# A change to a kernel

A Trainium2 kernel in Tile. Each change is traced through the code before it is run; then its result is given, and at the end why.

## The inputs

From the reference program:

~~~python
kernel_name = 'mk_flamingo_gated_d1_seqx_r4_439fe1'
~~~

The reference program's inputs, by name, type and shape:

~~~text
x: float32 [8, 256, 512]
ctx_2048: float32 [8, 256, 512]
g_xattn: float32 [1]
g_ffn: float32 [1]
L0_xattn_Wq: float32 [1024, 512]
L0_xattn_Wk: float32 [512, 128]
L0_xattn_Wv: float32 [512, 128]
L0_xattn_Wsk: float32 [512, 128]
L0_xattn_Wsv: float32 [512, 128]
L0_xattn_Wo: float32 [512, 512]
L0_ffn_w_router: float32 [512, 128]
L0_ffn_w_gate: float32 [512, 2048]
L0_ffn_w_up: float32 [512, 2048]
L0_ffn_w_down: float32 [256, 512]
L0_ffn_amplitudes: float32 [128, 8, 2]
L0_ffn_expert_scale: float32 [128]
L0_ffn_shared_w_gate: float32 [512, 512]
L0_ffn_shared_w_up: float32 [512, 512]
L0_ffn_shared_w_down: float32 [512, 512]
~~~

## The kernel

This version passes the check below.

~~~python
from contextlib import ExitStack
from itertools import chain
import concourse.bass as bass
import concourse.tile as tile
from concourse import mybir
from concourse._compat import with_exitstack
from concourse.masks import make_identity
F32 = mybir.dt.float32
I32 = mybir.dt.int32
AF = mybir.ActivationFunctionType
ALU = mybir.AluOpType
AX = mybir.AxisListType
P = 128
B, T, HID = 8, 256, 512
NT = T // P
NC = HID // P
H, HK, D = 32, 8, 16
G = H // HK
NPAIR = HK // 2
Q = 32
NB = T // Q
NW = 3
WIN = 64
COLS = NW * 2 * Q
NK, I = 8, 256
NK2 = NK // 2
E, TOPK = 128, 4
SI = 512
NSI = SI // P
LN_EPS, EPS = 1e-5, 1e-8
MASKED = 1e32
@with_exitstack
def gated_block(
    ctx: ExitStack,
    tc: tile.TileContext,
    x: bass.AP,
    context_t: bass.AP,
    g_xattn: bass.AP,
    g_ffn: bass.AP,
    wq: bass.AP,
    wk: bass.AP,
    wv: bass.AP,
    wsk: bass.AP,
    wsv: bass.AP,
    wo: bass.AP,
    w_router: bass.AP,
    w_gate: bass.AP,
    w_up: bass.AP,
    w_down: bass.AP,
    amplitudes: bass.AP,
    expert_scale: bass.AP,
    sw_gate: bass.AP,
    sw_up: bass.AP,
    sw_down: bass.AP,
    out: bass.AP,
):
    nc = tc.nc
    const = ctx.enter_context(tc.tile_pool(name="const", bufs=1))
    one = ctx.enter_context(tc.tile_pool(name="one", bufs=1))
    two = ctx.enter_context(tc.tile_pool(name="two", bufs=2))
    three = ctx.enter_context(tc.tile_pool(name="three", bufs=3))
    small = ctx.enter_context(tc.tile_pool(name="small", bufs=4))
    PS = bass.MemoryType.PSUM
    ps_sc = ctx.enter_context(tc.tile_pool(name="ps_sc", bufs=4, space=PS))
    ps_pj = ctx.enter_context(tc.tile_pool(name="ps_pj", bufs=1, space=PS))
    ps_tl = ctx.enter_context(tc.tile_pool(name="ps_tl", bufs=1, space=PS))
    ps_gu = ctx.enter_context(tc.tile_pool(name="ps_gu", bufs=2, space=PS))
    loaded = {}
    def load(b):
        xt = three.tile([P, NT, HID], F32, tag="x", name=f"x_{b}")
        ctT = two.tile([P, NC, T], F32, tag="ctT", name=f"ctT_{b}")
        nc.sync.dma_start(xt, x[b].rearrange("(t p) d -> p t d", p=P))
        nc.sync.dma_start(ctT, context_t[b].rearrange("(c p) t -> p c t", p=P))
        loaded[b] = xt, ctT
    def weight(src, rows, cols, name, eng):
        t = const.tile([P, rows // P, cols], F32, tag=name, name=name)
        eng.dma_start(t, src.rearrange("(c p) n -> p c n", p=P))
        return t
    load(0)
    wsk_sb = weight(wsk, HID, HK * D, "wsk", nc.scalar)
    wk_sb = weight(wk, HID, HK * D, "wk", nc.scalar)
    wq_sb = const.tile([P, 2 * NC, HID], F32, tag="wq", name="wq")
    for half, eng in enumerate((nc.scalar, nc.sync)):
        eng.dma_start(
            wq_sb[:, half * NC : (half + 1) * NC, :],
            wq[half * HID : (half + 1) * HID].rearrange("(c p) n -> p c n", p=P),
        )
    wsv_sb = weight(wsv, HID, HK * D, "wsv", nc.scalar)
    wv_sb = weight(wv, HID, HK * D, "wv", nc.sync)
    load(1)
    ident = const.tile([P, P], F32, tag="ident", name="ident")
    make_identity(nc, ident)
    neghalf = const.tile([P, NT], F32, tag="neghalf", name="neghalf")
    nc.gpsimd.memset(neghalf, -0.5)
    def norm(xt, tiles, name):
        n = len(tiles)
        stats = small.tile([P, NT, 6], F32, tag="stats", name=f"st_{name}")
        mv = small.tile([P, NT, 2], F32, tag="mv", name=f"mv_{name}")
        for j, t in enumerate(tiles):
            nc.vector.bn_stats(stats[:, j, :], xt[:, t, :])
            nc.vector.bn_aggr(mv[:, j, :], stats[:, j, :])
        veps = small.tile([P, NT], F32, tag="veps", name=f"ve_{name}")
        nc.vector.tensor_scalar(veps[:, :n], mv[:, :n, 1], LN_EPS, None, op0=ALU.add)
        rstd = small.tile([P, NT], F32, tag="rstd", name=f"rs_{name}")
        nc.gpsimd.tensor_tensor(rstd[:, :n], veps[:, :n], neghalf[:, :n], ALU.pow)
        def normed():
            xns = []
            for j, t in enumerate(tiles):
                xn = two.tile([P, HID], F32, tag="xn", name=f"xn_{name}_{t}")
                nc.vector.tensor_scalar(
                    xn, xt[:, t, :], mv[:, j, 0:1], rstd[:, j : j + 1],
                    op0=ALU.subtract, op1=ALU.mult,
                )
                xns.append(xn)
            return xns
        return normed
    def transposed(dst, src, t, name, bank):
        pt = bank([P, NC, P], f"tr_{name}_{t}")
        for c in range(NC):
            nc.tensor.transpose(pt[:, c, :], src[:, c * P : (c + 1) * P], ident)
        return lambda: nc.scalar.copy(dst[:, :, t * P : (t + 1) * P], pt)
    first_normed = norm(loaded[0][0], range(NT), "a0")()
    rows_i = const.tile([P, 1], I32, tag="rows_i", name="rows_i")
    nc.gpsimd.iota(rows_i, pattern=[[0, 1]], base=0, channel_multiplier=1)
    odd_i = const.tile([P, 1], I32, tag="odd_i", name="odd_i")
    nc.vector.tensor_scalar(
        odd_i, rows_i, D, D.bit_length() - 1, op0=ALU.bitwise_and, op1=ALU.logical_shift_right
    )
    kmask = const.tile([P, 2], F32, tag="kmask", name="kmask")
    nc.vector.tensor_copy(kmask[:, 1:2], odd_i)
    nc.vector.tensor_scalar(
        kmask[:, 0:1], kmask[:, 1:2], -1.0, 1.0, op0=ALU.mult, op1=ALU.add
    )
    dist = const.tile([P, NW * Q], F32, tag="dist", name="dist")
    slope = const.tile([P, 1], F32, tag="slope", name="slope")
    for g in range(G):
        d = dist[g * Q : (g + 1) * Q, :]
        nc.gpsimd.iota(
            d, pattern=[[-1, NW * Q]], base=WIN, channel_multiplier=1,
            allow_small_or_imprecise_dtypes=True,
        )
        nc.gpsimd.affine_select(
            out=d, in_=d, compare_op=ALU.is_ge, fill=MASKED, base=WIN,
            pattern=[[-1, NW * Q]], channel_multiplier=1,
        )
        nc.gpsimd.affine_select(
            out=d, in_=d, compare_op=ALU.is_ge, fill=MASKED, base=-1,
            pattern=[[1, NW * Q]], channel_multiplier=-1,
        )
        nc.gpsimd.memset(slope[g * Q : (g + 1) * Q, :], 2.0 ** (-8.0 * g / H))
    nbias = const.tile([P, HK, NW, 2, Q], F32, tag="nbias", name="nbias")
    for kv in range(HK):
        for s in range(2):
            nc.gpsimd.tensor_scalar(
                nbias[:, kv, :, s, :], dist.rearrange("p (w k) -> p w k", k=Q),
                slope, 2.0 ** (-8.0 * G * kv / H), op0=ALU.mult, op1=ALU.mult,
            )
    vpad = const.tile([P, NT * 2, (2 * HK + 1) * D], F32, tag="vpad", name="vpad")
    nc.gpsimd.memset(vpad.rearrange("p a n -> p (a n)"), 0.0)
    vbd = const.tile([P, P // Q, NT * 2, HK, 2 * D], F32, tag="vbd", name="vbd")
    gates = const.tile([P, 2], F32, tag="gates", name="gates")
    tg = const.tile([P, 2], F32, tag="tg", name="tg")
    wo_sb = const.tile([P, 2, 2, HID], F32, tag="wo", name="wo")
    mix = const.tile([E, NK], F32, tag="mix", name="mix")
    later = {}
    def other_weights():
        nc.sync.dma_start(gates[:, 0:1], g_xattn.partition_broadcast(P))
        nc.sync.dma_start(gates[:, 1:2], g_ffn.partition_broadcast(P))
        wo_v = wo.rearrange("(c kg r) n -> c r kg n", c=4, kg=4)
        for c in range(4):
            nc.sync.dma_start(
                wo_sb[c * 32 : (c + 1) * 32].rearrange("r kh gp n -> r (kh gp) n"), wo_v[c]
            )
        amp = const.tile([E, NK, 2], F32, tag="amp", name="amp")
        nc.sync.dma_start(amp, amplitudes)
        escale = const.tile([E, 1], F32, tag="escale", name="escale")
        nc.sync.dma_start(escale, expert_scale.rearrange("(e o) -> e o", o=1))
        later["wr"] = weight(w_router, HID, E, "wr", nc.sync)
        load_gu(0)
        load_gu(1)
        later["wd"] = weight(w_down, I, HID, "wd", nc.sync)
        later["sd"] = weight(sw_down, SI, HID, "sd", nc.sync)
        return amp, escale
    def coefficients(amp, escale):
        nc.scalar.activation(tg, gates, AF.Tanh)
        psq = const.tile([E, NK, 2], F32, tag="psq", name="psq")
        nc.gpsimd.tensor_tensor(psq, amp, amp, ALU.mult)
        nc.gpsimd.tensor_tensor(mix, psq[:, :, 0], psq[:, :, 1], ALU.add)
        msum = const.tile([E, 1], F32, tag="msum", name="msum")
        nc.vector.tensor_reduce(msum, mix, AX.X, ALU.add)
        nc.vector.tensor_scalar(msum, msum, EPS, None, op0=ALU.add)
        mrec = const.tile([E, 1], F32, tag="mrec", name="mrec")
        nc.vector.reciprocal(mrec, msum)
        nc.vector.tensor_scalar(mix, mix, mrec, escale, op0=ALU.mult, op1=ALU.mult)
        nc.vector.tensor_scalar(mix, mix, 0.5, None, op0=ALU.mult)
    wgu = {}
    PIECES = NK2 + 1
    def load_gu(i):
        if i >= B * PIECES:
            return
        k2 = i % PIECES
        for name, routed, shared in (("wg", w_gate, sw_gate), ("wu", w_up, sw_up)):
            t = two.tile([P, NC, 2 * I], F32, tag=name, name=f"{name}_{i}")
            src = routed[:, k2 * 2 * I : (k2 + 1) * 2 * I] if k2 < NK2 else shared
            nc.sync.dma_start(t, src.rearrange("(c p) n -> p c n", p=P))
            wgu[name, i] = t
    AFTER, BEFORE = 2.5, 2.0
    projected = {}
    def project(b):
        def bank(shape, name):
            pool, tag = (ps_gu, "gu") if b < 2 else (ps_pj, "pj")
            return pool.tile(shape, F32, tag=tag, name=name)
        if b > 1:
            load(b)
            yield 14.0
        xt, ctT = loaded[b]
        if b == 0:
            xns = first_normed
        else:
            normed = norm(xt, range(NT), f"a{b}")
            yield 3.0
            xns = normed()
            yield 3.0
        xnT = two.tile([P, NC, T], F32, tag="xo", name=f"xnT_{b}")
        for t in range(NT):
            evict = transposed(xnT, xns[t], t, f"x{b}", bank)
            yield AFTER
            evict()
            yield BEFORE
        kT = two.tile([P, 2, NB, 2, Q], F32, tag="kT", name=f"kT_{b}")
        pk = bank([P, 2, T], f"pk_{b}")
        for s, (w_sb, src) in enumerate(((wsk_sb, ctT), (wk_sb, xnT))):
            for c in range(NC):
                nc.tensor.matmul(
                    pk[:, s, :], lhsT=w_sb[:, c, :], rhs=src[:, c, :],
                    start=(c == 0), stop=(c == NC - 1),
                )
            yield AFTER
        for par in range(2):
            for s in range(2):
                nc.scalar.activation(
                    kT[:, par, :, s, :], pk[:, s, :].rearrange("p (b k) -> p b k", k=Q),
                    AF.Copy, scale=kmask[:, par : par + 1],
                )
        yield BEFORE
        qT = two.tile([P, NB, G, Q], F32, tag="qT", name=f"qT_{b}")
        for g in range(G):
            pq = bank([P, T], f"pq_{b}_{g}")
            for c in range(2 * NC):
                nc.tensor.matmul(
                    pq, lhsT=wq_sb[:, c, g * P : (g + 1) * P],
                    rhs=(ctT if c < NC else xnT)[:, c % NC, :],
                    start=(c == 0), stop=(c == 2 * NC - 1),
                )
                if c % NC == NC - 1:
                    yield AFTER
            nc.scalar.activation(
                qT[:, :, g, :], pq.rearrange("p (b q) -> p b q", q=Q), AF.Copy, scale=-0.25
            )
            yield BEFORE
        projected[b] = kT, qT
        pv = bank([P, NT, 2, HK * D], f"pv_{b}")
        for t in range(NT):
            for s, (w_sb, src) in enumerate(((wsv_sb, ctT), (wv_sb, xnT))):
                for c in range(NC):
                    nc.tensor.matmul(
                        pv[:, t, s, :], lhsT=src[:, c, t * P : (t + 1) * P], rhs=w_sb[:, c, :],
                        start=(c == 0), stop=(c == NC - 1),
                    )
            yield AFTER
        nc.scalar.copy(
            vpad[:, :, D:].rearrange("p a (k r) -> p a k r", r=2 * D)[:, :, :, :D],
            pv.rearrange("p t s (k d) -> p (t s) k d", d=D),
        )
        yield BEFORE
    def attention(b):
        kT, qT = projected.pop(b)
        oT = two.tile([P, 2, 2, T], F32, tag="xo", name=f"oT_{b}")
        groups = [
            (par, qb)
            for t in range(NT)
            for par in range(2)
            for qb in range(t * NB // NT, (t + 1) * NB // NT, 2)
        ]
        def first_col(qb):
            return max(0, NW - 1 - qb) * 2 * Q
        def score(i):
            par, qb0 = groups[i]
            scs = [
                ps_sc.tile([P, 2 * COLS + 2 * Q], F32, tag="sc", name=f"sc_{b}_{i}_{p}")
                for p in range(NPAIR)
            ]
            for j in range(2):
                qb = qb0 + j
                first = max(0, qb - NW + 1)
                for p in range(NPAIR):
                    rows = slice(32 * p, 32 * (p + 1))
                    nc.tensor.matmul(
                        scs[p][:, j * COLS + first_col(qb) : (j + 1) * COLS],
                        lhsT=qT[rows, qb].rearrange("p g q -> p (g q)"),
                        rhs=kT[rows, par, first : qb + 1].rearrange("p b s k -> p (b s k)"),
                        start=True, stop=True,
                    )
            return scs
        def soften(i, j, p, scs, pr, nmax, den):
            par, qb0 = groups[i]
            lo = first_col(qb0 + j)
            nc.vector.tensor_tensor_reduce(
                out=pr[:, p, lo:], in0=scs[p][:, j * COLS + lo : (j + 1) * COLS],
                in1=nbias[:, 2 * p + par].rearrange("p w s k -> p (w s k)")[:, lo:],
                scale=1.0, scalar=3.0e38, op0=ALU.add, op1=ALU.min,
                accum_out=nmax[:, p : p + 1],
            )
            nc.scalar.activation(
                pr[:, p, lo:], pr[:, p, lo:], AF.Exp,
                bias=nmax[:, p : p + 1], scale=-1.0, accum_out=den[:, p : p + 1],
            )
        def divide(i, j, pr, den):
            lo = first_col(groups[i][1] + j)
            rden = small.tile([P, NPAIR], F32, tag="rden", name=f"rd_{b}_{i}_{j}")
            nc.vector.reciprocal(rden, den)
            for p in range(NPAIR):
                nc.gpsimd.tensor_scalar(
                    pr[:, p, lo:], pr[:, p, lo:], rden[:, p : p + 1], 1.0,
                    op0=ALU.mult, op1=ALU.mult,
                )
        def turn(i, j, pr, pt):
            lo = first_col(groups[i][1] + j)
            nc.vector.transpose(pt[:, j, :, lo:], pr[:, :, lo:])
        def values(i, s, pt, scs):
            par, qb0 = groups[i]
            kbs = range(max(0, qb0 - NW + 1), qb0 + 2)
            for kb in kbs:
                lo, hi = max(kb, qb0) - qb0, min(kb + NW, qb0 + 2) - qb0
                for c in range(NPAIR):
                    for gp in range(2):
                        rows = slice(64 * gp, 64 * (gp + 1))
                        col = ((NW - 1 - qb0 - lo + kb) * 2 + s) * Q
                        at = pt[rows, lo, c, col : col + Q]
                        moving = bass.AP(
                            tensor=at.tensor, offset=at.offset,
                            ap=[list(at.ap[0]), [NPAIR * COLS - 2 * Q, hi - lo], [1, Q]],
                        )
                        nc.tensor.matmul(
                            scs[gp][
                                32 * c : 32 * (c + 1), 2 * COLS + lo * Q : 2 * COLS + hi * Q
                            ],
                            lhsT=vbd[
                                rows, kb % (P // Q), kb // (P // Q) * 2 + s, 2 * c + par, :
                            ],
                            rhs=moving,
                            start=(kb == kbs[0] and s == 0),
                            stop=(kb == kbs[-1] and s == 1),
                            skip_group_check=True,
                        )
        def take(i, scs):
            par, qb0 = groups[i]
            for gp in range(2):
                nc.scalar.copy(
                    oT[:, gp, par, qb0 * Q : (qb0 + 2) * Q], scs[gp][:, 2 * COLS :]
                )
        n = len(groups)
        prs, dens, pts = {}, {}, {}
        for u in range(2 * n + 4):
            i, j = divmod(u, 2)
            if u == 1:
                for qd in range(P // Q):
                    for g in range(G):
                        at = D * (1 - g % 2)
                        nc.sync.dma_start(
                            vbd[g * Q : (g + 1) * Q, qd].rearrange("p a k r -> p a (k r)"),
                            vpad[qd * Q : (qd + 1) * Q, :, at : at + 2 * HK * D],
                        )
            if j == 0:
                if i < n:
                    scs = score(i)
                else:
                    scs = [
                        ps_sc.tile([P, 2 * COLS + 2 * Q], F32, tag="sc", name=f"sc_{b}_{i}_{p}")
                        for p in range(2)
                    ]
            if i >= 2:
                values(i - 2, j, pts[i - 2], scs)
                if j == 1:
                    pts.pop(i - 2)
            if i < n:
                prs[u] = small.tile([P, NPAIR, COLS], F32, tag="pr", name=f"pr_{b}_{u}")
                nmax = small.tile([P, NPAIR], F32, tag="nmax", name=f"nm_{b}_{u}")
                dens[u] = small.tile([P, NPAIR], F32, tag="den", name=f"dn_{b}_{u}")
            yield 1.0
            for step, ps in enumerate(((0,), (1, 2), (3,))):
                for p in ps:
                    if i < n:
                        soften(i, j, p, scs, prs[u], nmax, dens[u])
                if step == 1 and j == 1 and i >= 2:
                    take(i - 2, scs)
                    if i - 2 == n // 2 - 1:
                        start(tail(b, 0, oT), 0.37, total=37.0)
                if step == 0 and 0 <= u - 1 < 2 * n:
                    divide((u - 1) // 2, (u - 1) % 2, prs[u - 1], dens.pop(u - 1))
                if step == 2 and 0 <= u - 2 < 2 * n:
                    if j == 0:
                        pts[i - 1] = two.tile(
                            [P, 2, NPAIR, COLS], F32, tag="pt", name=f"pt_{b}_{i - 1}"
                        )
                    turn(i - 1, j, prs.pop(u - 2), pts[i - 1])
                if u < 2 * n + 2:
                    yield 1.0 if i < n else 0.5
        start(tail(b, 1, oT), 0.37 if b > 0 else 0.30, total=37.0)
        yield 0.1
    hTs, coef = {}, {}
    def tail(b, t, oT):
        def bank(shape, name):
            return ps_tl.tile(shape, F32, tag="tl", name=name)
        n = f"{b}_{t}"
        xt, _ = loaded[b]
        yield 2.0
        po = bank([P, HID], f"po_{n}")
        for ch in range(4):
            nc.tensor.matmul(
                po, lhsT=oT[:, ch // 2, ch % 2, t * P : (t + 1) * P],
                rhs=wo_sb[:, ch % 2, ch // 2, :], start=(ch == 0), stop=(ch == 3),
            )
        yield 4.5
        nc.vector.scalar_tensor_tensor(
            out=xt[:, t, :], in0=po, scalar=tg[:, 0:1], in1=xt[:, t, :],
            op0=ALU.mult, op1=ALU.add,
        )
        normed = norm(xt, [t], f"f{b}")
        yield 2.5
        (xn,) = normed()
        yield 3.0
        if t == 0:
            hTs[b] = two.tile([P, NC, T], F32, tag="hT", name=f"hT_{b}")
        hT = hTs[b]
        evict = transposed(hT, xn, t, f"f{b}", bank)
        yield 3.0
        evict()
        yield 1.5
        pl = bank([P, E], f"pl_{n}")
        for c in range(NC):
            nc.tensor.matmul(
                pl, lhsT=hT[:, c, t * P : (t + 1) * P], rhs=later["wr"][:, c, :],
                start=(c == 0), stop=(c == NC - 1),
            )
        yield 3.5
        nmax = small.tile([P, 1], F32, tag="rnm", name=f"rnm_{n}")
        nc.vector.tensor_reduce(nmax, pl, AX.X, ALU.max, negate=True)
        prob = two.tile([P, E + 4], F32, tag="prob", name=f"prob_{n}")
        nc.gpsimd.memset(prob[:, E:], -1.0)
        den = small.tile([P, 1], F32, tag="rdn", name=f"rdn_{n}")
        nc.scalar.activation(prob[:, :E], pl, AF.Exp, bias=nmax, scale=1.0, accum_out=den)
        yield 2.5
        rden = small.tile([P, 1], F32, tag="rrd", name=f"rrd_{n}")
        nc.vector.reciprocal(rden, den)
        nc.vector.tensor_scalar(prob[:, :E], prob[:, :E], rden, None, op0=ALU.mult)
        top = small.tile([P, 8], F32, tag="top", name=f"top_{n}")
        nc.vector.max(out=top, in_=prob[:, :E])
        tsum = small.tile([P, 1], F32, tag="tsum", name=f"tsum_{n}")
        nc.vector.tensor_reduce(tsum, top[:, :TOPK], AX.X, ALU.add)
        nc.vector.memset(top[:, TOPK:], -1.0)
        rest = two.tile([P, E + 4], F32, tag="rest", name=f"rest_{n}")
        nc.vector.match_replace(out=rest, in_to_replace=top, in_values=prob, imm_value=0.0)
        sel = rest[:, :E]
        nc.vector.tensor_sub(sel, prob[:, :E], sel)
        nc.vector.tensor_scalar(tsum, tsum, EPS, None, op0=ALU.add)
        rts = small.tile([P, 1], F32, tag="rts", name=f"rts_{n}")
        nc.vector.reciprocal(rts, tsum)
        yield 4.0
        pst = bank([P, P], f"pst_{n}")
        nc.tensor.transpose(pst, sel, ident)
        yield 3.0
        selT = one.tile([P, P], F32, tag="selT", name=f"selT_{n}")
        nc.scalar.copy(selT, pst)
        yield 1.5
        pc = bank([P, NK], f"pc_{n}")
        nc.tensor.matmul(pc, lhsT=selT, rhs=mix, start=True, stop=True)
        yield 3.0
        cf = small.tile([P, NK], F32, tag="cf", name=f"cf_{n}")
        nc.vector.tensor_scalar(cf, pc, rts, None, op0=ALU.mult)
        coef[b, t] = cf
        yield 0.0
    def feed_forward(b):
        hT = hTs[b]
        xt, _ = loaded.pop(b)
        late = None
        mixed = [one.tile([P, I], F32, tag=f"mixed{t}", name=f"mixed_{b}_{t}") for t in range(NT)]
        order = [(0, 0), (1, 0), (0, 1), (1, 1), (2, 0), (2, 1), (3, 0), (3, 1)]
        for k2, t in order:
            i = b * PIECES + k2
            n = f"{b}_{t}_{k2}"
            gate = ps_gu.tile([P, 2 * I], F32, tag="gu", name=f"gu_{n}_0")
            up = None
            for name in ("wg", "wu"):
                w_sb = wgu[name, i]
                if name == "wu":
                    up = ps_gu.tile([P, 2 * I], F32, tag="gu", name=f"gu_{n}_1")
                for c in range(NC):
                    nc.tensor.matmul(
                        gate if up is None else up, lhsT=hT[:, c, t * P : (t + 1) * P],
                        rhs=w_sb[:, c, :], start=(c == 0), stop=(c == NC - 1),
                    )
                if name == "wg":
                    if late is not None:
                        late()
                        late = None
                    yield 3.5
            th = two.tile([P, 2 * I], F32, tag="th", name=f"th_{n}")
            nc.scalar.activation(th, gate, AF.Tanh, scale=0.5)
            nc.vector.scalar_tensor_tensor(
                out=th, in0=th, scalar=1.0, in1=gate, op0=ALU.add, op1=ALU.mult
            )
            def late(t=t, k2=k2, th=th, up=up):
                nc.vector.tensor_mul(th, th, up)
                for j in range(2):
                    k = 2 * k2 + j
                    part, cf = th[:, j * I : (j + 1) * I], coef[b, t][:, k : k + 1]
                    if k == 0:
                        nc.vector.tensor_scalar(mixed[t], part, cf, None, op0=ALU.mult)
                    else:
                        nc.vector.scalar_tensor_tensor(
                            out=mixed[t], in0=part, scalar=cf, in1=mixed[t],
                            op0=ALU.mult, op1=ALU.add,
                        )
            if t == 1:
                load_gu(i + 2)
            yield 3.5
        i = b * PIECES + NK2
        shT = one.tile([P, NSI, T], F32, tag="shT", name=f"shT_{b}")
        mTs, pm = [], None
        for ic in range(NSI):
            pg = ps_gu.tile([P, 2, T], F32, tag="gu", name=f"ps_{b}_{ic}")
            for j, name in enumerate(("wg", "wu")):
                for c in range(NC):
                    nc.tensor.matmul(
                        pg[:, j, :], lhsT=wgu[name, i][:, c, ic * P : (ic + 1) * P],
                        rhs=hT[:, c, :], start=(c == 0), stop=(c == NC - 1),
                    )
            late()
            def late(ic=ic, pg=pg):
                th = two.tile([P, 2 * I], F32, tag="th", name=f"sth_{b}_{ic}")
                nc.scalar.activation(th[:, :T], pg[:, 0, :], AF.Tanh, scale=0.5)
                nc.vector.scalar_tensor_tensor(
                    out=th[:, :T], in0=th[:, :T], scalar=1.0, in1=pg[:, 0, :],
                    op0=ALU.add, op1=ALU.mult,
                )
                nc.vector.scalar_tensor_tensor(
                    out=shT[:, ic, :], in0=th[:, :T], scalar=0.5, in1=pg[:, 1, :],
                    op0=ALU.mult, op1=ALU.mult,
                )
            if pm is not None:
                mTs.append(one.tile([P, 2, P], F32, tag=f"mT{t}", name=f"mT_{b}_{t}"))
                nc.scalar.copy(mTs[t], pm)
                pm = None
            yield 3.5
            t = ic - (NSI - NT) + 1
            if 0 <= t < NT:
                pm = ps_pj.tile([P, 2, P], F32, tag="pj", name=f"pm_{b}_{t}")
                for j in range(2):
                    nc.tensor.transpose(pm[:, j, :], mixed[t][:, j * P : (j + 1) * P], ident)
        late()
        load_gu(i + 2)
        for t in range(NT):
            n = f"{b}_{t}"
            po = ps_gu.tile([P, HID], F32, tag="gu", name=f"pd_{n}")
            for j in range(2):
                nc.tensor.matmul(
                    po, lhsT=mTs[t][:, j, :], rhs=later["wd"][:, j, :],
                    start=(j == 0), stop=False,
                )
            for ic in range(NSI):
                nc.tensor.matmul(
                    po, lhsT=shT[:, ic, t * P : (t + 1) * P], rhs=later["sd"][:, ic, :],
                    start=False, stop=(ic == NSI - 1),
                )
            yield 5.0
            nc.vector.scalar_tensor_tensor(
                out=xt[:, t, :], in0=po, scalar=tg[:, 1:2], in1=xt[:, t, :],
                op0=ALU.mult, op1=ALU.add,
            )
            nc.sync.dma_start(out[b, t * P : (t + 1) * P, :], xt[:, t, :])
    active = []
    now = [0.0]
    def start(gen, length, at=None, total=8.0):
        active.append([now[0] if at is None else at, gen, length / total])
    def run(until):
        while active:
            item = min(active, key=lambda a: a[0])
            if item[0] >= until:
                return
            now[0] = item[0]
            cost = next(item[1], None)
            if cost is None:
                active.remove(item)
            else:
                item[0] += cost * item[2]
    with tc.manual_schedule():
        chunks = chain(project(0), project(1))
        while 0 not in projected:
            next(chunks)
        coef_in = other_weights()
        now[0] = -0.11
        for k, _ in enumerate(attention(0)):
            slot, at = divmod(k, 4)
            if at == 0 or (at == 2 and slot < 9):
                next(chunks, None)
            if k == 24:
                coefficients(*coef_in)
            if at % 2 == 0 and active:
                next(active[0][1], None)
        for _ in chunks:
            pass
        for b in range(B):
            run(float(b) if b > 0 else -0.1)
            start(feed_forward(b), b + 1.0 - now[0], total=80.5)
            if b + 1 < B:
                start(attention(b + 1), 0.90, at=b + 0.01, total=71.0)
            if b + 2 < B:
                start(project(b + 2), 0.71, at=b + 0.005, total=71.0)
        run(float(B + 1))
_INS = [
    "x", "ctx_2048", "g_xattn", "g_ffn",
    "L0_xattn_Wq", "L0_xattn_Wk", "L0_xattn_Wv", "L0_xattn_Wsk", "L0_xattn_Wsv", "L0_xattn_Wo",
    "L0_ffn_w_router", "L0_ffn_w_gate", "L0_ffn_w_up", "L0_ffn_w_down",
    "L0_ffn_amplitudes", "L0_ffn_expert_scale",
    "L0_ffn_shared_w_gate", "L0_ffn_shared_w_up", "L0_ffn_shared_w_down",
]
def kernel(**inputs):
    import numpy as np
    import concourse.bacc as bacc
    from concourse.bass_utils import run_bass_kernel_spmd
    nc = bacc.Bacc("TRN2", target_bir_lowering=False, num_devices=1)
    arrays, args = {}, []
    for name in _INS:
        a = np.asarray(inputs[name])
        if name == "L0_xattn_Wq":
            a = a.reshape(-1, HK, G, D).transpose(0, 2, 1, 3).reshape(a.shape)
        if name == "ctx_2048":
            a = a.transpose(0, 2, 1)
        a = np.ascontiguousarray(a)
        arrays[f"in_{name}"] = a
        args.append(
            nc.dram_tensor(f"in_{name}", a.shape, mybir.dt.from_np(a.dtype), kind="ExternalInput").ap()
        )
    args.append(nc.dram_tensor("out_0", (B, T, HID), F32, kind="ExternalOutput").ap())
    with tile.TileContext(nc) as tc:
        gated_block(tc, *args)
    r = run_bass_kernel_spmd(nc, [arrays], core_ids=[0])
    return r.results[0]["out_0"]
~~~

## The check

Each version is built for the chip and then run in the instruction-level simulator with its race detector on. The run must end, and the outputs must be finite and agree with the reference within bounds. A version can fail by a data race, a semaphore race, a deadlock, NaN or inf, wrong values, a read of memory that it has not written, or a refusal by the build. The simulator fills memory that was never written with NaN and refuses most reads of bytes that still belong to an earlier tile. Tile gives a tile its slot at its first write; tiles of one tag take their slots in the order in which the code first writes them, while other ready work may be reordered; a deadlock over slots is found when the kernel is built.

## Change 1, to the kernel above

~~~diff
--- before.py
+++ after.py
@@ -21,7 +21,7 @@
 NB = T // Q
 NW = 3
 WIN = 64
-COLS = NW * 2 * Q
+COLS = 2 * NW * Q
 NK, I = 8, 256
 NK2 = NK // 2
 E, TOPK = 128, 4
@@ -148,13 +148,11 @@
             pattern=[[1, NW * Q]], channel_multiplier=-1,
         )
         nc.gpsimd.memset(slope[g * Q : (g + 1) * Q, :], 2.0 ** (-8.0 * g / H))
-    nbias = const.tile([P, HK, NW, 2, Q], F32, tag="nbias", name="nbias")
+    nbias = const.tile([P, HK, NW * Q], F32, tag="nbias", name="nbias")
     for kv in range(HK):
-        for s in range(2):
-            nc.gpsimd.tensor_scalar(
-                nbias[:, kv, :, s, :], dist.rearrange("p (w k) -> p w k", k=Q),
-                slope, 2.0 ** (-8.0 * G * kv / H), op0=ALU.mult, op1=ALU.mult,
-            )
+        nc.gpsimd.tensor_scalar(
+            nbias[:, kv], dist, slope, 2.0 ** (-8.0 * G * kv / H), op0=ALU.mult, op1=ALU.mult
+        )
     vpad = const.tile([P, NT * 2, (2 * HK + 1) * D], F32, tag="vpad", name="vpad")
     nc.gpsimd.memset(vpad.rearrange("p a n -> p (a n)"), 0.0)
     vbd = const.tile([P, P // Q, NT * 2, HK, 2 * D], F32, tag="vbd", name="vbd")
@@ -212,7 +210,7 @@
             return pool.tile(shape, F32, tag=tag, name=name)
         if b > 1:
             load(b)
-            yield 14.0
+            yield 24.0
         xt, ctT = loaded[b]
         if b == 0:
             xns = first_normed
@@ -227,7 +225,7 @@
             yield AFTER
             evict()
             yield BEFORE
-        kT = two.tile([P, 2, NB, 2, Q], F32, tag="kT", name=f"kT_{b}")
+        kT = two.tile([P, 2, 2, T], F32, tag="kT", name=f"kT_{b}")
         pk = bank([P, 2, T], f"pk_{b}")
         for s, (w_sb, src) in enumerate(((wsk_sb, ctT), (wk_sb, xnT))):
             for c in range(NC):
@@ -239,8 +237,7 @@
         for par in range(2):
             for s in range(2):
                 nc.scalar.activation(
-                    kT[:, par, :, s, :], pk[:, s, :].rearrange("p (b k) -> p b k", k=Q),
-                    AF.Copy, scale=kmask[:, par : par + 1],
+                    kT[:, par, s, :], pk[:, s, :], AF.Copy, scale=kmask[:, par : par + 1],
                 )
         yield BEFORE
         qT = two.tile([P, NB, G, Q], F32, tag="qT", name=f"qT_{b}")
@@ -282,12 +279,12 @@
             for par in range(2)
             for qb in range(t * NB // NT, (t + 1) * NB // NT, 2)
         ]
-        def first_col(qb):
-            return max(0, NW - 1 - qb) * 2 * Q
+        def seen(row, qb):
+            return row.rearrange("p (s k) -> p s k", s=2)[:, :, max(0, NW - 1 - qb) * Q :]
         def score(i):
             par, qb0 = groups[i]
             scs = [
-                ps_sc.tile([P, 2 * COLS + 2 * Q], F32, tag="sc", name=f"sc_{b}_{i}_{p}")
+                ps_sc.tile([P, 2 * COLS + P], F32, tag="sc", name=f"sc_{b}_{i}_{p}")
                 for p in range(NPAIR)
             ]
             for j in range(2):
@@ -296,50 +293,58 @@
                 for p in range(NPAIR):
                     rows = slice(32 * p, 32 * (p + 1))
                     nc.tensor.matmul(
-                        scs[p][:, j * COLS + first_col(qb) : (j + 1) * COLS],
+                        seen(scs[p][:, j * COLS : (j + 1) * COLS], qb),
                         lhsT=qT[rows, qb].rearrange("p g q -> p (g q)"),
-                        rhs=kT[rows, par, first : qb + 1].rearrange("p b s k -> p (b s k)"),
+                        rhs=kT[rows, par, :, first * Q : (qb + 1) * Q],
                         start=True, stop=True,
                     )
             return scs
         def soften(i, j, p, scs, pr, nmax, den):
             par, qb0 = groups[i]
-            lo = first_col(qb0 + j)
+            part = seen(pr[:, p, :], qb0 + j)
+            n = part.shape[2]
+            bias = nbias[:, 2 * p + par, NW * Q - n :]
             nc.vector.tensor_tensor_reduce(
-                out=pr[:, p, lo:], in0=scs[p][:, j * COLS + lo : (j + 1) * COLS],
-                in1=nbias[:, 2 * p + par].rearrange("p w s k -> p (w s k)")[:, lo:],
+                out=part, in0=seen(scs[p][:, j * COLS : (j + 1) * COLS], qb0 + j),
+                in1=bass.AP(
+                    tensor=bias.tensor, offset=bias.offset,
+                    ap=[list(bias.ap[0]), [0, 2], [1, n]],
+                ),
                 scale=1.0, scalar=3.0e38, op0=ALU.add, op1=ALU.min,
                 accum_out=nmax[:, p : p + 1],
             )
             nc.scalar.activation(
-                pr[:, p, lo:], pr[:, p, lo:], AF.Exp,
-                bias=nmax[:, p : p + 1], scale=-1.0, accum_out=den[:, p : p + 1],
+                part, part, AF.Exp, bias=nmax[:, p : p + 1], scale=-1.0,
+                accum_out=den[:, p : p + 1],
             )
         def divide(i, j, pr, den):
-            lo = first_col(groups[i][1] + j)
             rden = small.tile([P, NPAIR], F32, tag="rden", name=f"rd_{b}_{i}_{j}")
             nc.vector.reciprocal(rden, den)
             for p in range(NPAIR):
+                part = seen(pr[:, p, :], groups[i][1] + j)
                 nc.gpsimd.tensor_scalar(
-                    pr[:, p, lo:], pr[:, p, lo:], rden[:, p : p + 1], 1.0,
-                    op0=ALU.mult, op1=ALU.mult,
-                )
-        def turn(i, j, pr, pt):
-            lo = first_col(groups[i][1] + j)
-            nc.vector.transpose(pt[:, j, :, lo:], pr[:, :, lo:])
-        def values(i, s, pt, scs):
-            par, qb0 = groups[i]
-            kbs = range(max(0, qb0 - NW + 1), qb0 + 2)
+                    part, part, rden[:, p : p + 1], 1.0, op0=ALU.mult, op1=ALU.mult
+                )
+        def turn(u, pr, pt):
+            qb = groups[u // 2][1] + u % 2
+            lo = max(0, NW - 1 - qb) * Q
+            nc.vector.transpose(
+                pt[:, u % 4].rearrange("p c (s k) -> p (c s) k", s=2)[:, :, lo:],
+                pr.rearrange("p c (s k) -> p (c s) k", s=2)[:, :, lo:],
+            )
+        def values(m, s, pt, scs):
+            par, qb0 = groups[2 * m]
+            kbs = range(max(0, qb0 - NW + 1), qb0 + P // Q)
             for kb in kbs:
-                lo, hi = max(kb, qb0) - qb0, min(kb + NW, qb0 + 2) - qb0
+                lo, hi = max(kb, qb0) - qb0, min(kb + NW - qb0, P // Q)
                 for c in range(NPAIR):
                     for gp in range(2):
                         rows = slice(64 * gp, 64 * (gp + 1))
-                        col = ((NW - 1 - qb0 - lo + kb) * 2 + s) * Q
+                        col = (s * NW + NW - 1 - qb0 - lo + kb) * Q
                         at = pt[rows, lo, c, col : col + Q]
                         moving = bass.AP(
                             tensor=at.tensor, offset=at.offset,
-                            ap=[list(at.ap[0]), [NPAIR * COLS - 2 * Q, hi - lo], [1, Q]],
+                            ap=[list(at.ap[0]), [NPAIR * COLS - Q, hi - lo], [1, Q]],
                         )
                         nc.tensor.matmul(
                             scs[gp][
@@ -353,11 +358,11 @@
                             stop=(kb == kbs[-1] and s == 1),
                             skip_group_check=True,
                         )
-        def take(i, scs):
-            par, qb0 = groups[i]
+        def take(m, scs):
+            par, qb0 = groups[2 * m]
             for gp in range(2):
                 nc.scalar.copy(
-                    oT[:, gp, par, qb0 * Q : (qb0 + 2) * Q], scs[gp][:, 2 * COLS :]
+                    oT[:, gp, par, qb0 * Q : qb0 * Q + P], scs[gp][:, 2 * COLS :]
                 )
         n = len(groups)
         prs, dens, pts = {}, {}, {}
@@ -371,20 +376,19 @@
                             vbd[g * Q : (g + 1) * Q, qd].rearrange("p a k r -> p a (k r)"),
                             vpad[qd * Q : (qd + 1) * Q, :, at : at + 2 * HK * D],
                         )
+            m = i // 2 - 1 if i >= 3 and i % 2 else None
             if j == 0:
                 if i < n:
                     scs = score(i)
-                else:
+                elif m is not None:
                     scs = [
-                        ps_sc.tile([P, 2 * COLS + 2 * Q], F32, tag="sc", name=f"sc_{b}_{i}_{p}")
+                        ps_sc.tile([P, 2 * COLS + P], F32, tag="sc", name=f"sc_{b}_{i}_{p}")
                         for p in range(2)
                     ]
-            if i >= 2:
-                values(i - 2, j, pts[i - 2], scs)
-                if j == 1:
-                    pts.pop(i - 2)
+            if m is not None:
+                values(m, j, pts[m], scs)
             if i < n:
-                prs[u] = small.tile([P, NPAIR, COLS], F32, tag="pr", name=f"pr_{b}_{u}")
+                prs[u] = three.tile([P, NPAIR, COLS], F32, tag="pr", name=f"pr_{b}_{u}")
                 nmax = small.tile([P, NPAIR], F32, tag="nmax", name=f"nm_{b}_{u}")
                 dens[u] = small.tile([P, NPAIR], F32, tag="den", name=f"dn_{b}_{u}")
             yield 1.0
@@ -392,18 +396,19 @@
                 for p in ps:
                     if i < n:
                         soften(i, j, p, scs, prs[u], nmax, dens[u])
-                if step == 1 and j == 1 and i >= 2:
-                    take(i - 2, scs)
-                    if i - 2 == n // 2 - 1:
+                if step == 1 and j == 1 and m is not None:
+                    take(m, scs)
+                    if m == n // 4 - 1:
                         start(tail(b, 0, oT), 0.37, total=37.0)
                 if step == 0 and 0 <= u - 1 < 2 * n:
                     divide((u - 1) // 2, (u - 1) % 2, prs[u - 1], dens.pop(u - 1))
                 if step == 2 and 0 <= u - 2 < 2 * n:
-                    if j == 0:
-                        pts[i - 1] = two.tile(
-                            [P, 2, NPAIR, COLS], F32, tag="pt", name=f"pt_{b}_{i - 1}"
+                    k = (u - 2) // 4
+                    if (u - 2) % 4 == 0:
+                        pts[k] = two.tile(
+                            [P, P // Q, NPAIR, COLS], F32, tag="pt", name=f"pt_{b}_{k}"
                         )
-                    turn(i - 1, j, prs.pop(u - 2), pts[i - 1])
+                    turn(u - 2, prs.pop(u - 2), pts[k])
                 if u < 2 * n + 2:
                     yield 1.0 if i < n else 0.5
         start(tail(b, 1, oT), 0.37 if b > 0 else 0.30, total=37.0)
@@ -459,7 +464,7 @@
         tsum = small.tile([P, 1], F32, tag="tsum", name=f"tsum_{n}")
         nc.vector.tensor_reduce(tsum, top[:, :TOPK], AX.X, ALU.add)
         nc.vector.memset(top[:, TOPK:], -1.0)
-        rest = two.tile([P, E + 4], F32, tag="rest", name=f"rest_{n}")
+        rest = one.tile([P, E + 4], F32, tag="rest", name=f"rest_{n}")
         nc.vector.match_replace(out=rest, in_to_replace=top, in_values=prob, imm_value=0.0)
         sel = rest[:, :E]
         nc.vector.tensor_sub(sel, prob[:, :E], sel)
@@ -616,7 +621,7 @@
             if b + 1 < B:
                 start(attention(b + 1), 0.90, at=b + 0.01, total=71.0)
             if b + 2 < B:
-                start(project(b + 2), 0.71, at=b + 0.005, total=71.0)
+                start(project(b + 2), 0.81, at=b + 0.005, total=81.0)
         run(float(B + 1))
 _INS = [
     "x", "ctx_2048", "g_xattn", "g_ffn",
~~~

### Trace

1. The hunks, in order.
- `COLS`: still 192; the layout of a score row becomes (s, w, q).
- `nbias`: [P,8,3,2,32] becomes [P,8,96], one GpSimd write per kv.
- `yield 24.0` after `load(b)`: moves the emission order of `project`.
- `kT`: [P,2,2,T], same bytes; the evacuation writes `kT[:, par, s, :]`.
- `seen` replaces `first_col`; tag "sc" grows to 2*192+128 columns.
- Score matmul: output is a [P,2,n] view, `rhs` a [32,2,n] view.
- `soften`, `divide`: strided views, `in1` with a step-0 dim.
- `turn`: writes `pt[:, u % 4]`.
- `values`, `take`: four query blocks, new `col`, step `NPAIR * COLS - Q`.
- Loop: new `m`; "pr" moves from `small` (4) to `three` (3); "pt" doubles.
- "rest" moves from `two` to `one`.
- `project` starts with 0.81 over 81.0.

2. PSUM space. "sc" is 512 fp32 = 2048 bytes, exactly one bank. Banks: 4+1+1+2 = 8, as before.

3. SBUF growth per partition. `nbias` 6144 to 3072: −3072. "pt" 2×6144 to 2×12288: +12288. "pr" 4×3072 to 3×3072: −3072. "rest" 528, padded to 544: −544. Net +5600 bytes. The shrinking of three tags suggests a tight total, so it is formed.

4. Total in bytes, tiles rounded to 32.
- const: wsk, wk, wsv, wv, wr 5×2048 = 10240; wq 16384; ident 512; dist 384; nbias 3072; vpad 4×272×4 = 4352; vbd 4×4×8×32×4 = 16384; wo 8192; wd 4096; sd 8192; amp, psq 128; eleven tiny tiles (neghalf, rows_i, odd_i, kmask, slope, gates, tg, mix, escale, msum, mrec) 352. Sum 72288.
- one: selT 512, mixed 2048, shT 4096, mT 2048, rest 544. Sum 9248.
- two, per slot: ctT 4096, xn 2048, wg 8192, wu 8192, xo 4096, kT 4096, qT 4096, pt 12288, hT 4096, prob 544, th 2048 = 53792; doubled 107584.
- three: (x 4096 + pr 3072)×3 = 21504.
- small: stats 64, and mv, veps, rstd, rden, nmax, den, rnm, rdn, rrd, top, tsum, rts, cf 13×32 = 416; 480×4 = 1920.
Total 212544. The Trainium skill, page "SBUF — State Buffer", gives 224 KiB active less 16 KiB of DMA scratch, about 208 KiB = 212992. The total fits by a few hundred bytes. The margin is smaller than the 544 saved on "rest", which agrees with the move of that tag. Any further reserve is not printed.

5. Score columns. For qb=0: `seen` starts at 2×32 = 64, n = 32, `rhs` covers keys 0:32, both s. For qb=1: start 32, n = 64, keys 0:64. For qb=5: start 0, keys 96:192, n = 96. Window slot w holds key block qb−2+w, matching `dist` column w×32+k. The output spans at most 192 columns inside one bank. `start=True` clears bits, not data, and each region is written once, so j=1 leaves j=0 readable.

6. `soften`. `bias = nbias[:, 2p+par, 96-n:]` picks the same window tail, repeated over s by `[0, 2]`; the later dims stay inside the row. One input is PSUM, one SBUF. The min and the Exp sum run over 2n elements, both sources, the same set as before. Only columns that the matmul wrote are read.

7. `turn`. The (c s) merge: c steps 192, s steps 96 with count 2, so it merges to step 96, count 8. The slice `lo:` (64, 32, 0) is 32-aligned, so each 32×32 block stays whole, and only the part written by `soften` is read. Called with u−2 = v: group v//2, block `qb0 + v % 2`, slot `v % 4`, tile `pts[v // 4]`. Groups: (0,0),(0,2),(1,0),(1,2),(0,4),(0,6),(1,4),(1,6). So `pts[0]` holds par 0, qb 0..3; `pts[1]` par 1, qb 0..3; `pts[2]` par 0, qb 4..7; `pts[3]` par 1, qb 4..7. `groups[2 * m]` gives the matching par and qb0.

8. `values` indices. Slot l is query block qb0+l, needing window w = kb−qb0−l+2. `col = (3s + 2 − qb0 − lo + kb)×32` is that for l = lo; the next slot is 768 on and one window back, 768−32 = 736, the printed step. For qb0=0: kb=0 gives lo 0, hi 3, windows 2,1,0; slot 0 reads only w=2, slot 1 reads w≥1, both written. kb=3: lo 3, hi 4, w=2. For qb0=4: kb=2 gives lo 0, hi 1, w=0; kb=4 lo 0, hi 3; kb=7 lo 3, hi 4. `vbd` index for kb=7: 3 and 2+s, in range. Output columns end at 384+128 = 512.

9. Accumulation. Does a column first met without `start` add onto stale data? The Trainium skill, page "PSUM — Partial Sum Buffer", states that a first matmul clears the bits over the whole bank on the quadrants written, and later ones overwrite where the bit is clear. At kb = kbs[0], s = 0, each (c, gp) has its own quadrant c of bank `scs[gp]` and starts once. Later columns (96:128 for qb0=0) are clear and get overwritten. All score matmuls of group i are issued at j=0 before `values`, and matmuls complete in program order; none touches these banks between s=0 (j=0) and s=1 (j=1). All 128 columns are written before `take`.

10. Timing of m. m=0 at i=3 (u=6,7), m=1 at i=5, m=2 at i=7, m=3 at i=9 (u=18,19). `pts[0]` needs turns v=0..3, emitted at u=2..5; done before u=6. `pts[3]` needs v=12..15, at u=14..17; done before u=18. At i=8, m is None and i≥n, so `scs` is untouched. At i=9 two fresh "sc" tiles take slots of group 7's tiles, whose last readers are emitted at u=15. `tail(b, 0)` starts at m = 1, when both par for tokens 0:128 are in `oT`.

11. Slots. "pt": `pts[2]` is first written at u=10, and the readers of `pts[0]` end at u=7; `pts[3]` at u=14 follows readers of `pts[1]` at u=11. "pr": tile u is first written at step 0 of u; tile u−3 was released by `turn` at step 2 of u−1, earlier on the same engine. Three slots suffice. The next `attention` starts at b+1.01, after this one ends near b+0.91.

12. "rest" in one slot. Its last reader is `transpose(pst, sel, ident)`, about 0.04 after the write. Tail 0 starts at u=11, roughly 44 units in, tail 1 at about 71; the gap is 27×0.0127 ≈ 0.34. The reader precedes the next write by far. For b=0 the startup loop only advances `active[0]`, and tail 1 reaches its write 0.2 after it starts.

13. `project` pace. The rate stays 0.01; the load wait grows from 0.14 to 0.24, shifting the rest by 0.10. Yields total about 24+6+9+7+28+7 = 81. The `vpad` write of `project(b+2)` lands near b+0.8, after the `vbd` DMAs of `attention(b+1)` at u=1. The "xo" slot for `xnT_{b+2}` (near b+0.33) needs `oT_b` released; its last reader `po` in tail 1 is near b−0.07. Tag "pj": `pv` is written near b+0.745 and evacuated near b+0.795; `pm` is written near b+(56+7)/80.5 ≈ b+0.78. Here `pm` waits on `pv`, whose ScalarE copy is emitted at about 0.005+0.24+0.06+0.09+0.07+0.28+0.05 = 0.795, after the transposes at 0.783 and the next matmuls. The copy of `pm` comes at the ic=2 step, which follows at once, at 0.783, on ScalarE ahead of the `pv` copy if these estimates hold.

14. Step 13 is rechecked. `feed_forward` yields: 8×7 = 56, then ic=0 and ic=1 yield 3.5 each. `t = ic − 1` is computed after the yield, so `pm` for t=0 is written on resumption at 63 units, and its copy follows in ic=2 with no yield between. Total yields are 56+14+10 = 80. The start is `now[0]`, slightly before b, scale about (1+δ)/80.5, so 63 units is b+0.783 less a little. In `project`, each resumption runs code then yields: `pv` t=0 at 0.005+0.74 = 0.745, t=1 at 0.77, copy at 0.795. Recount of the front: 24+3+3 = 30; transposes 9 gives 39; `pk` 5+2 gives 46; q 4×7 gives 74. These hold. So `pm` is written while `pv` holds the single "pj" slot.

15. The cycle. ScalarE order is: copy of `pm` (0.783), then copy of `pv` (0.795). `pm` needs the slot that the `pv` copy frees. Before the change `pv` was freed at 0.695. Whether `manual_schedule` pins engine order is not printed. Tile may reorder other ready work: the `pv` copy depends only on matmuls emitted earlier and on `vpad` readers long done, so it can be issued first. A pinned order would deadlock at build.

16. Forecast. Indices, accumulation bits and SBUF space close. The one open fault is the "pj" overlap at b=0..5. The finely tuned yields and `manual_schedule` indicate that emission order is kept, which makes the cycle of step 15 the likeliest first failure, found at build.

Verdict before the run: it deadlocks (chance of passing: 35 in 100).

### Result

The version deadlocked.

~~~text
DeadlockException: Deadlock detected!
Tile wg_6_2243 (needed by I-2244, InstDMACopy from kernel.py::203) is waiting for a slot of tag 'wg' of pool 'two' (bufs=2); all of that tag's slots are held by wg_4_1676, wg_5_1895.
Tile pm_0_0_2099 (needed by I-2100, InstMatmult from kernel.py::565) is waiting for a slot of tag 'pj' of pool 'ps_pj' (bufs=1); all of that tag's slots are held by pv_2_2077.
If the tiles on a line above must be live at the same time, raise bufs= for their tag or give some of them another tag.
  line 651, in kernel: with tile.TileContext(nc) as tc:
~~~

## Trying a fix

Step 15 found this fault. In the message `pv_2` holds the one "pj" slot that `pm_0_0` needs, because `yield 24.0` puts the `pv` copy after the `pm` copy. `wg_6` waits behind it: `wg_4` still has readers in the shared chunks after `pm_0_0`. The pause must shrink.

~~~diff
--- before.py
+++ after.py
@@ -211,5 +211,5 @@
         if b > 1:
             load(b)
-            yield 24.0
+            yield 14.0
         xt, ctT = loaded[b]
         if b == 0:
~~~

The rate stays 0.01, as 0.81 over 81. The `pv_2` copy moves from 0.795 to 0.695. With `feed_forward(0)` started at -0.11 and stretched to 1.11, `pm_0_0` comes at -0.11 + 63 × 1.11 / 80.5, about 0.759, so the slot is free. The "xo", "kT" and "vpad" orders return to the passing version's side. The remaining risk is a fault in the new layout, which the deadlock may have hidden. Chance of passing: 88 in 100.

The patched version passed the check.

The run confirms that the shorter pause clears the deadlock and that the remaining layout passes in the simulator; nothing was run on a chip. The patch cures the fault for the check. It gives up the longer wait after `load(b)`. "The pause must shrink" is too strong: a lower rate for `project` (less than 0.81 over 81) could also bring the `pv` copy before 0.759 (not run). The single edit covers every `project(b)` that uses the "pj" tag, since all with `b > 1` share that yield; batches 0 and 1 take their banks from "gu".

## Why change 1 failed

The deciding rule, from code and message: on a one-slot tag under `manual_schedule`, neither a tile's last reader nor anything it depends on may stand, in its engine's order, behind the next tile's first write or behind an instruction that depends on that write. Emitting the last reader before that write is enough, but a later reader is not in itself a deadlock. That each engine's emission order is kept there is inferred from the deadlock. Before the change the `pv` copy at b + 0.695 preceded every `pm`, even the early one at 0.759 in the first batch; only this timing protected the slot, with no spare bank behind it.

On a chip. The build stops while the instructions are being ordered, so no program exists and nothing reaches a chip.

The trace in hindsight. The forecast was right. Steps 13 and 14 decided it: `pm` is written while `pv` holds the "pj" slot.

Step 14 is false for b=0, the reported case: "b+0.783 less a little"; the start at −0.11 gives 0.759. The times 0.78 and 0.783 for `pm` in steps 13 and 15 are false for b=0 in the same way. Step 13 is also false in saying that `xnT_{b+2}` "needs `oT_b` released": one free "xo" slot is enough, and that of `xnT_{b+1}` is freed earlier, by its last `pv` matmuls. Step 15 is false for b=0 in "depends only on matmuls emitted earlier": the t=1 `pv` matmuls at 0.77 follow the `pm` transposes of 0.759, so the cycle already closes on TensorE. Step 12: "roughly 44 units in" is 46, and the gap is 0.32, not 0.34.

Step 15 left open, and step 16 guessed, that `manual_schedule` keeps emission order; the deadlock supports this for the order within each engine. The patched version keeps the layout and pool changes, so the space of step 4 fits and the indices hold in the simulator.

To carry over. When a change alters yields or rates of interleaved generators that share a `bufs=1` tag, compute the time of each tile's first write and last reader. Where they overlap, look on each engine for a cycle through the waiting write. Do the first batch separately, because its start time and rate differ.
